# A change to a kernel

A Trainium2 kernel in raw Bass for eight cores. Each change is traced through the code before it is run; then its result is given, and at the end why.

## The inputs

From the reference program:

~~~python
kernel_name = 'mk_hybrid_d1_jaxref_1024_02ed6e'
~~~

The reference program's inputs, by name, type and shape, before any split over the cores:

~~~text
L0_attn_a_x: float32 [16, 2048, 1024]
L0_attn_a_Wq: float32 [1024, 1024]
L0_attn_a_bq: float32 [1024]
L0_attn_a_Wk: float32 [1024, 1024]
L0_attn_a_bk: float32 [1024]
L0_attn_a_Wv: float32 [1024, 1024]
L0_attn_a_bv: float32 [1024]
L0_attn_a_Wo: float32 [1024, 1024]
L0_attn_b_Wq: float32 [1024, 1024]
L0_attn_b_Wk: float32 [1024, 1024]
L0_attn_b_Wv: float32 [1024, 1024]
L0_attn_b_Wo: float32 [1024, 1024]
L0_attn_b_bo: float32 [1024]
L0_ffn_Wp1: float32 [1024, 128]
L0_ffn_bp1: float32 [128]
L0_ffn_Wp2: float32 [128, 8]
L0_ffn_bp2: float32 [8]
L0_ffn_W1: float32 [8, 1024, 2048]
L0_ffn_b1: float32 [8, 2048]
L0_ffn_W2: float32 [8, 2048, 1024]
L0_ffn_b2: float32 [8, 1024]
L0_ffn_Wo: float32 [1024, 1024]
L0_ffn_bo: float32 [1024]
~~~

## The kernel

This version passes the check below. Parts that the changes do not touch are left out, as marked.

~~~python
import numpy as np
from contextlib import ExitStack
import concourse.bass as bass
import concourse.mybir as mybir
from concourse.bass_utils import run_bass_kernel_spmd
from concourse.bass_core_rust import IndirectOffsetOnAxis
F32 = mybir.dt.float32
BF16 = mybir.dt.bfloat16
I32 = mybir.dt.int32
ALU = mybir.AluOpType
AX = mybir.AxisListType
AF = mybir.ActivationFunctionType
B, S, D = 16, 2048, 1024
H, HD = 16, 64
NSEQ = 2
NT = S // 128
NG = S // 512
# ... lines 18 to 22 left out
SCALE_B = float(64 ** -0.25)
# ... lines 24 to 28 left out
SEMS = (
# ... lines 30 to 37 left out
    "lna",
# ... lines 39 to 41 left out
    "tr",
    "tra",
# ... lines 44 to 51 left out
    "ones",
    "wks", "wr0", "wr1",
    "vmm",
    "vev",
    "qmh",
    "qmm",
    "qev",
    "st",
    "ex",
    "pvh",
    "pv",
    "nev",
    "nrm",
    "omh",
    "om",
    "res",
    "xl",
    "rl0", "rl1", "rl2", "rl3", "bo3",
    "rpe",
    "rac",
    "rdv",
    "rpl",
# ... lines 74 to 80 stand in the diff
    "rev",
    "prep",
    "padd",
    "bq_",
    "bk_",
    "bv_",
    "qsm",
    "qex",
    "qn",
    "qt",
    "qte",
    "kst",
    "kex",
    "vcp",
    "ks",
    "ksd",
    "ctx",
    "cne",
    "att",
    "aev",
    "az",
)
class Table:
# ... lines 104 to 110 left out
    def N(self, sem, key=None, by=1):
        self.n[sem] = self.n.get(sem, 0) + by
        if key is not None:
            self.at[sem, key] = self.n[sem]
        return by
    def V(self, sem, key):
        return self.at[sem, key] if self.known else self.at.get((sem, key), 1)
    def last(self, sem):
        return self.n[sem]
def emit(nc, T):
    N, V, last = T.N, T.V, T.last
# ... lines 122 to 138 left out
    sm = {name: es.enter_context(nc.semaphore(name)) for name in SEMS}
# ... lines 140 to 209 left out
    def layer(n, w1, w2, wo, h, xnT, rs, bo, xn, xt, more):
# ... lines 211 to 216 left out
        f.xnT = [put(xnT[i], f"f_xnT{n}{i}", [128, NCH, 512], BF16) for i in range(2)]
# ... lines 218 to 220 left out
        f.xt = put(xt, f"f_xt{n}", [128, 8, D])
        f.r1 = put(more, f"r1_{n}", [128, 4])
        return f
    F_ = {1: layer(1, (0, 64), (136, 48), 32, 96, (152, 112), 120, 128, 132, 160, 192),
          3: layer(3, (0, 64), (32, 48), 96, 128, (120, 112), 144, 152, 156, 160, 192)}
    def router_place(tag, off, off_w):
# ... lines 227 to 238 left out
        r.lg = sb(f"lg_{tag}", [128, NEXP])
# ... lines 240 to 252 left out
    b_xne = put(44, "b_xne", [128, D], BF16)
    b_xn = put(152, "b_xn", [128, 2, D], BF16)
    b_xnT = put(156, "b_xnT", [128, 2, NCH, 128], BF16)
    qsub = put(160, "qsub", [128, D])
    eq = sb("eq", [128, 2, D], BF16)
# ... lines 258 to 266 left out
    mx16 = sb("mx16", [128, H])
    sm16 = sb("sm16", [128, H])
    kk = sb("kk", [128, 2, NCH])
    rk = sb("rk", [128, 2, NCH])
    def extra(j):
        return (j - 9) // 2 if j in (9, 11, 13, 15) else None
    def b_slot(k):
        return (k + 4) % 6
    wide = [es.enter_context(nc.psum_tensor(f"wide{i}", [128, 2, 512], F32)) for i in range(2)]
    bank = [es.enter_context(nc.psum_tensor(f"bank{i}", [128, 512], F32)) for i in range(4, 8)]
    half = [wide[0][:, 0, :], wide[0][:, 1, :], wide[1][:, 0, :], wide[1][:, 1, :]] + [b[:] for b in bank]
    def flip(i):
        return half[i].bitcast(BF16).rearrange("p (c t) -> p c t", c=NCH)
# ... lines 280 to 290 left out
    def stats_at(s, ci):
        t0 = 4 if s == 0 else 8
        tt = flip_at(s, ci)
        return ([t0, t0 + 1] if ci == 0 else []) + ([tt + 2] if tt is not None and tt + 2 < NT else [])
# ... lines 295 to 298 left out
    def ln_sem(s, t):
        return "lnv" if s == 1 and t < 8 else "lna"
    def pool_init(g):
# ... lines 302 to 305 left out
        for b in range(NG):
            g.wait_ge(sm["const"], last("const"))
            g.memset(poff[32 * b:32 * b + 32, :], float(512 * b)).then_inc(sm["const"], N("const"))
        g.wait_ge(sm["const"], last("const"))
# ... lines 310 to 313 left out
        g.wait_ge(sm["const"], last("const"))
        g.iota(pos[:], pattern=[[1, 512]], base=0, channel_multiplier=0, allow_small_or_imprecise_dtypes=True)
        g.wait_ge(sm["const"], last("const"))
# ... lines 317 to 321 left out
        g.wait_ge(sm["const"], last("const"))
# ... lines 323 to 338 left out
        g.memset(lnk[:], float(-np.log(SCALE_B)))
# ... lines 340 to 345 left out
    def pool_rstd(g, key):
# ... lines 347 to 349 left out
        g.wait_ge(sm["lnr"], last("lnr"))
        g.tensor_tensor(rn[:, i, 0:1], rn[:, i, 0:1], mhalf[:, 0:1], ALU.pow).then_inc(sm["lnr"], N("lnr"))
        g.wait_ge(sm["lnr"], last("lnr"))
# ... lines 353 to 359 left out
    def pool_attn_a(g, n):
        for s in range(NSEQ):
# ... lines 362 to 366 left out
            for g_ in range(NG):
                if s == 1 and g_ == 1:
                    pool_router_ones(g, 1, 0)
                for c in range(NCH):
# ... lines 371 to 378 left out
                    if s == 0 and c == 7:
                        if g_ == 0:
                            load_w(g, n, "wq", w_q, dr["aWqT"])
                        elif g_ == 1:
# ... lines 383 to 385 left out
                        elif g_ == 2:
# ... lines 387 to 395 left out
            if s == 1:
                g.wait_ge(sm["rdv"], V("rdv", (1, 0, "idx")))
# ... lines 398 to 425 left out
    def gather_w1(g, n, s, cs):
        for c in cs:
            g.indirect_dma_start(F_[n].w1[s][:, c, :], None, dr["fW1"][:],
# ... lines 429 to 433 left out
    def gather_w2(g, n, s, cs):
        for c in cs:
            if c >= 8:
                g.wait_ge(sm[f"g2{c % 8}"], V(f"g2{c % 8}", (n, s, c - 8)))
            g.indirect_dma_start(F_[n].w2[s][c // 8][:, c % 8, :], None, dr["fW2"][:],
# ... lines 439 to 446 left out
    def pool_router(g, n, s):
        r = R_[n, s]
        g.wait_ge(sm["rdv"], V("rdv", (n, s, "var")))
        g.tensor_tensor(r.var[:], r.var[:], mhalf[:, 0:1], ALU.pow).then_inc(sm["rpl"], N("rpl", (n, s, "rstd")))
    def pool_ffn(g, n):
        f = F_[n]
# ... lines 453 to 458 left out
        for G in range(2 * NG):
# ... lines 460 to 464 left out
            elif n == 1:
# ... lines 466 to 470 left out
            for tl in range(4):
# ... lines 472 to 475 left out
                g.tensor_add(f.xt[:, k % 8, :], f.xt[:, k % 8, :], f.bo[:]).then_inc(sm["padd"], N("padd", (n, k)))
            if G == 1:
                pool_router(g, n, 1)
                g.wait_ge(sm["rdv"], V("rdv", (n, 1, "idx")))
# ... lines 480 to 492 left out
    def pool_attn_b(g, n):
        nj = NSEQ * NT
        for k in range(nj - 5, nj):
            stored(g, (1, k))
        g.memset(cn[:], 0.0).then_inc(sm["az"], N("az", (n, "cn")))
        for j in range(nj):
# ... lines 499 to 502 left out
            g.wait_ge(sm["lna"], V("lna", (n, j)))
# ... lines 504 to 509 left out
            g.wait_ge(sm["qsm"], V("qsm", (n, j, "rec")))
            if j > 1:
                g.wait_ge(sm["qt"], V("qt", (n, j - 2)))
            g.tensor_tensor(qn_[:, j % 2, :].rearrange("p (h d) -> p h d", h=H),
                            eq[:, j % 2, :].rearrange("p (h d) -> p h d", h=H),
                            sm16[:, :, None].broadcast_to([128, H, HD]), ALU.mult
                            ).then_inc(sm["qn"], N("qn", (n, j)))
            if j + 2 < nj:
                pool_rstd(g, (n, j + 2))
            if extra(j + 1) is not None:
                pool_rstd(g, (3, extra(j + 1)))
# ... lines 521 to 523 left out
            if i == 0:
                g.wait_ge(sm["rdv"], V("rdv", (3, 0, "idx")))
            if 0 <= i < 4:
                gather_w1(g, 3, 0, range(2 * i, 2 * i + 2))
            elif 4 <= i < 8:
                gather_w2(g, 3, 0, range(2 * i - 8, 2 * i - 6))
            elif i == 8:
                g.wait_ge(sm["bq_"], V("bq_", (n, nj - 1, 1)))
# ... lines 532 to 541 left out
    def store_x(sy, n, key, src, s, t):
        i = stores[0] % 4
        if stores[0] >= 4:
            sy.wait_ge(sm[f"sd{i}"], last(f"sd{i}"))
# ... lines 546 to 548 left out
    def stored(sy, key):
        i = T.at.get(("slot", key), 0)
        sy.wait_ge(sm[f"sd{i}"], V(f"sd{i}", key))
    def all_stored(sy):
        for i in range(4):
            sy.wait_ge(sm[f"sd{i}"], last(f"sd{i}"))
# ... lines 555 to 560 left out
    def store_o(sy, s, t):
        sy.wait_ge(sm["res"], V("res", (0, s, t, 1)))
# ... lines 563 to 573 left out
    def sp_attn_a(sy, n):
        sy.dma_start(bq_c[:], dr["abq_fm"][:]).then_inc(sm["bq"], N("bq", n, 16))
        sy.dma_start(bk_c[:], dr["abk_fm"][:]).then_inc(sm["bk"], N("bk", n, 16))
        for t in range(NT):
            if t > 3:
                sy.wait_ge(sm["lna"], V("lna", (n, 0, t - 4)))
# ... lines 580 to 583 left out
        for s in range(NSEQ):
            for t in range(12):
                if t > 0:
                    stored(sy, (0, s, t - 1))
                elif s == 0:
                    sy.wait_ge(sm["lna"], V("lna", (n, 0, 12)))
                load_o(sy, s, t)
                for r in (2 * (t - 8), 2 * (t - 8) + 1):
                    if t >= 8 and s == 0:
                        if r > 0:
                            sy.wait_ge(sm["lnv"], V("lnv", (n, 1, r - 1)))
                        else:
                            sy.wait_ge(sm["lna"], V("lna", (n, 0, 13)))
                        load_kv(sy, 1, r)
                    elif t >= 8 and r < 4:
# ... lines 599 to 602 left out
            if s == 0:
# ... lines 604 to 610 left out
                stored(sy, (0, s, 11))
# ... lines 612 to 615 left out
                stored(sy, (0, s, 12))
                load_o(sy, s, 15)
                store_o(sy, s, 13)
                stored(sy, (0, s, 13))
# ... lines 620 to 625 left out
                for t in range(10, NT):
                    sy.wait_ge(sm["lna"], V("lna", (n, 1, t - 2)))
                    load_kv(sy, 1, t)
                sy.wait_ge(sm["lna"], V("lna", (n, 1, NT - 2)))
            else:
                stored(sy, (0, s, 11))
# ... lines 632 to 634 left out
                for k in range(4):
                    load_x(sy, 1, (1, k), f"ld{k + 4}", F_[1].xt[:, k, :], 0, k)
# ... lines 637 to 641 left out
    def flip_x(sy, n, k):
        f = F_[n]
        sy.wait_ge(sm["lna"], V("lna", (n, k)))
        sy.dma_start_transpose(f.xnT[k // 4 % 2][:, :, k % 4 * 128:(k % 4 + 1) * 128], f.xn[:, k % 2, :]
                               ).then_inc(sm[f"xt{k % 4}"], N(f"xt{k % 4}", (n, k), 16))
    def f_ld(k):
        return f"ld{(k + 4) % 8}"
    def sp_ffn(sy, n):
        f = F_[n]
# ... lines 651 to 653 left out
        else:
            sy.wait_ge(sm["lna"], V("lna", (2, NSEQ * NT - 1)))
        sy.dma_start(f.bo[:], dr["fbo"][0:1, :].partition_broadcast(128)).then_inc(sm["bo3"], N("bo3", n, 16))
        nk = NSEQ * NT
        for k in range(0 if n == 3 else 4, 8):
            load_x(sy, n, (n, k), f_ld(k), f.xt[:, k % 8, :], k // NT, k % NT)
        load_router(sy, n, 1)
        for k in range(4, 8):
            flip_x(sy, n, k)
        for k in range(nk):
            sy.wait_ge(sm["res"], V("res", (n, k, 1)))
            store_x(sy, n, (n, k), f.xt[:, k % 8, :], k // NT, k % NT)
            if k + 8 < nk:
                stored(sy, (n, k))
                load_x(sy, n, (n, k + 8), f_ld(k + 8), f.xt[:, k % 8, :], (k + 8) // NT, (k + 8) % NT)
            if k % 4 == 3:
                for kk in range(k + 5, min(k + 9, nk)):
                    flip_x(sy, n, kk)
            if k == nk - 5 and n == 1:
                sy.wait_ge(sm["rdv"], V("rdv", (n, 1, "idx")))
                sy.dma_start(bbo_bc[:], dr["bbo"][0:1, :].partition_broadcast(128)).then_inc(sm["bo"], N("bo", 2, 16))
                sy.wait_ge(sm["hm"], V("hm", (n, 2 * NG - 1, NFC - 1)))
                for j in range(2):
                    load_b(sy, 2, j)
# ... lines 678 to 693 stand in the diff
                    sy.wait_ge(sm["lna"], V("lna", (3, e - 1)))
                stored(sy, (n, e))
                load_x(sy, 3, (3, "pre", e), "ldp", b_xe[:], 0, e)
            if k == NT:
                stored(sy, (n, NT - 1))
                load_router(sy, 3, 0)
    def sp_program(sy):
        sp_attn_a(sy, 0)
        sp_ffn(sy, 1)
        sp_attn_b(sy, 2)
        sp_ffn(sy, 3)
        all_stored(sy)
    def pe_flip(t, src, bk, sem, key):
        for c in range(NCH):
            ins = t.transpose(flip(bk)[:, c, :], src[:, c * 128:(c + 1) * 128], ident[:])
        ins.then_inc(sm[sem], N(sem, key))
    def slot_x(s, g_):
        return ring5[(3 * s + g_) % 5]
    def slot_q(s, g_):
        return ring5[(3 * s + 4 + g_) % 5]
    def pe_a_flip(t, n, s, tt):
        t.wait_ge(sm["lna"], V("lna", (n, s, tt)))
        if tt > 1 and ln_sem(s, tt - 2) == "lna":
            t.wait_ge(sm["tra"], V("tra", (n, s, tt - 2)))
        elif s > 0:
            t.wait_ge(sm["res"], V("res", (n, 0, NT - 1, tt % 2)))
            t.wait_ge(sm["trd"], V("trd", (n, s, 7)))
        pe_flip(t, xn_of[0 if s else tt % 2][:], 6 + tt % 2, "tr", (n, s, tt))
    def pe_early_flip(t, sem_key):
        t.wait_ge(sm["lnv"], V("lnv", sem_key))
        pe_flip(t, a_xn[:], 6, "tr", sem_key)
    def pe_router(t, n, s, step, bk):
# ... lines 726 to 730 left out
        elif step == 1:
            t.wait_ge(sm["rdv"], V("rdv", (n, s, "sq")))
            ins = t.matmul(half[bk][:, 8:16], r.ones[:], r.xq[:], start=True, stop=True)
        elif step == 2:
            t.wait_ge(sm["rdv"], V("rdv", (n, s, "xl")))
# ... lines 736 to 739 left out
        else:
            t.wait_ge(sm["rdv"], V("rdv", (n, s, "gcb")))
# ... lines 742 to 777 left out
    def pe_last_out(t, n, s, u):
        if u == 0:
            t.wait_ge(sm["nrm"], V("nrm", (s, NG * NCH - 1)))
        else:
            uu = (NG - 1) * 8 + u - 2
            t.wait_ge(sm["res"], V("res", (n, s, uu // 2, uu % 2)))
# ... lines 784 to 786 left out
    def pe_v(t, n, s, i, after):
        g_, tl, hf = i // 8, i // 2 % 4, i % 2
        if after is not None:
# ... lines 790 to 798 left out
    def pe_attn_a(t, n, s):
# ... lines 800 to 811 left out
        for g_ in range(NG):
            if ln_sem(s, g_ * 4 + 3) == "lna":
                t.wait_ge(sm["tra"], V("tra", (n, s, g_ * 4 + 3)))
            for c in range(NCH):
# ... lines 816 to 821 left out
                if tt is not None:
# ... lines 823 to 830 left out
        for j, i in enumerate(vo):
            if s == 1 and j < 2:
                continue
            if s == 1 and j == 2:
                t.wait_ge(sm["rdv"], V("rdv", (1, 0, "idx")))
# ... lines 836 to 851 left out
        def value_halves(i, rg):
            hp, kc = i // 16 % 8, i % 16
            if rg != turn[0]:
                t.wait_ge(sm["pvh"], last("pvh"))
# ... lines 856 to 878 left out
        def query_half(qg, r, k):
# ... lines 880 to 882 left out
            if k == 8:
                t.wait_ge(sm["qmh"], last("qmh"))
# ... lines 885 to 890 left out
        def out_half(qg, r, k):
# ... lines 892 to 894 left out
            if k == 0:
# ... lines 896 to 898 left out
                else:
                    u = (qg - 1) * 8 + r - 1
                    t.wait_ge(sm["res"], V("res", (n, s, u // 2, u % 2)))
            if k in (7, 15):
                t.wait_ge(sm["omh"], last("omh"))
# ... lines 904 to 928 left out
        for i in range(n_st):
            kc = i % 16
            if i + 2 >= n_st:
                t.wait_ge(sm["ex"], V("ex", (s, i)))
                between(i)
                for j in ([i - 1] if kc == 14 else [i - 1, i]):
                    values_whole(j)
                continue
            held = {0: [], 1: [], 2: [], 3: [i - 3, i - 2], 4: [i - 2, i - 1], 15: [i - 1, i]}.get(kc, [i - 1])
            if kc > 3:
                value_halves(held[0], turn[0])
            if kc == 4:
                value_halves(held[1], turn[0])
            t.wait_ge(sm["ex"], V("ex", (s, i)))
            if kc == 15:
                value_halves(held[1], turn[0])
            scores(i + 2)
            between(i)
            if kc == 2:
                value_halves(i - 2, turn[0])
                value_halves(i - 1, turn[0])
            for j in held:
                value_halves(j, 1 - turn[0])
            if held:
                turn[0] = 1 - turn[0]
    def pe_hidden(t, n, G, fc):
# ... lines 955 to 961 stand in the diff
            else:
                for k in range(G * 4, G * 4 + 4):
                    t.wait_ge(sm[f"xt{k % 4}"], V(f"xt{k % 4}", (n, k)))
        if fc > 1 or G > 0:
            t.wait_ge(sm["hev"], V("hev", (n, G, fc - 2) if fc > 1 else (n, G - 1, NFC - 2 + fc)))
        for c in range(NCH):
            if fc == 0 and G % NG == 0:
                t.wait_ge(sm[f"g1{c}"], V(f"g1{c}", (n, s)))
            ins = t.matmul(half[fc % 2], f.w1[s][:, c, fc * 128:(fc + 1) * 128], f.xnT[G % 2][:, c, :],
                           start=(c == 0), stop=(c == NCH - 1))
        ins.then_inc(sm["hm"], N("hm", (n, G, fc)))
    def pe_ffn(t, n, done):
        f = F_[n]
        for G in range(2 * NG):
            s = G // NG
            for fc in range(done if G == 0 else 0, NFC):
                pe_hidden(t, n, G, fc)
                if G == 0 and n == 1 and 4 <= fc < 12:
                    pe_last_out(t, 0, 1, fc - 4)
            for jc in range(NCH):
                if jc > 1 or G > 0:
                    t.wait_ge(sm["rev"], V("rev", (n, G, jc - 2) if jc > 1 else (n, G - 1, NCH - 2 + jc)))
                for fc in range(NFC):
                    if jc == 0:
                        t.wait_ge(sm["hev"], V("hev", (n, G, fc)))
                        if G % NG == 0:
                            t.wait_ge(sm[f"g2{fc % 8}"], V(f"g2{fc % 8}", (n, s, fc)))
                    ins = t.matmul(half[2 + jc % 2], f.w2[s][fc // 8][:, fc % 8, jc * 128:(jc + 1) * 128], f.h[:, fc, :],
                                   start=(fc == 0), stop=(fc == NFC - 1))
                ins.then_inc(sm["rm"], N("rm", (n, G, jc)))
                if G == 1 and jc % 2 == 0:
# ... lines 993 to 1001 stand in the diff
                if G > 0 or u > 1:
                    t.wait_ge(sm["res"], V("res", (n, k - 1, hf)))
                if G == 1 and u == 0:
                    t.wait_ge(sm["rdv"], V("rdv", (n, 1, "lg")))
                for jc in range(NCH):
                    if u == 0:
                        t.wait_ge(sm["rev"], V("rev", (n, G, jc)))
                        if G == 0 and jc % 4 == 0:
                            t.wait_ge(sm[f"wo{jc // 4}"], V(f"wo{jc // 4}", n))
# ... lines 1011 to 1021 stand in the diff
        att8 = half[4].rearrange("p (c t) -> p c t", c=NCH)
        ks8 = half[4][:, 0:16].rearrange("p (c b) -> p c b", c=NCH)
        def proj(j, w, wname, b0, sem):
            for hf in range(2):
                for cc in range(NCH):
                    if j == 0 and cc % 4 == 0:
                        t.wait_ge(sm[f"{wname}{cc // 4}"], V(f"{wname}{cc // 4}", n))
                    ins = t.matmul(half[b0 + hf], b_xnT[:, j % 2, cc, :], w[:, cc, hf * 512:(hf + 1) * 512],
                                   start=(cc == 0), stop=(cc == NCH - 1))
                ins.then_inc(sm[sem], N(sem, (n, j, hf)))
        def attend(j, b):
            u = j % NT * 2 + b
            if u == 0:
                return
            t.wait_ge(sm["cne"], V("cne", (n, j, b)))
            if b == 0:
                t.wait_ge(sm["qte"], V("qte", (n, j)))
                t.wait_ge(sm["ksd"], V("ksd", (n, j, "rd")))
            elif u > 1:
                t.wait_ge(sm["aev"], V("aev", (n, j, 0)))
            else:
                t.wait_ge(sm["qte"], V("qte", (n, j)))
                t.wait_ge(sm["ksd"], V("ksd", (n, j, "rd")))
            for c in range(NCH):
                ins = t.matmul(att8[:, c, :], cn[:, b, c, :], qts[:, j % 2, c, b * 64:(b + 1) * 64],
                               start=(c == 0), stop=(c == NCH - 1), skip_group_check=True)
            ins.then_inc(sm["att"], N("att", (n, j, b)))
        def context(j, b):
            u = j % NT * 2 + b
            if u == 2 * NT - 1:
                return
            r = slice(b * 64, b * 64 + 64)
            if b == 0:
                t.wait_ge(sm["vcp"], V("vcp", (n, j, 1)))
            if u == 0 and j > 0:
                t.wait_ge(sm["cne"], V("cne", (n, j - 1, 1)))
            for c in range(NCH):
                ins = t.matmul(C[c // 4][:, c % 4, :], kp[r, j % 2, c * 128:(c + 1) * 128],
                               vb[r, j % 2, c * 128:(c + 1) * 128], start=(u == 0 and c % 4 == 0), stop=True,
                               skip_group_check=True, tile_position=(b * 64, 0))
            ins.then_inc(sm["ctx"], N("ctx", (n, j, b)))
# ... lines 1063 to 1074 stand in the diff
                    t.wait_ge(sm["aev"], V("aev", (n, p - 1, 1)))
                for c in range(NCH):
                    ins = t.matmul(ks8[:, c, :], kp[:, p % 2, c * 128:(c + 1) * 128], mask2[:],
                                   start=(c == 0), stop=(c == NCH - 1), skip_group_check=True)
                ins.then_inc(sm["ks"], N("ks", (n, p)))
            if j < nj:
                if j > 1:
                    t.wait_ge(sm["res"], V("res", (n, j - 2, 1)))
                proj(j, x_k, "wk", 6, "bk_")
            else:
                pe_hidden(t, 3, 0, 0)
                pe_hidden(t, 3, 0, 1)
# ... lines 1087 to 1096 stand in the diff
                t.wait_ge(sm["qsm"], V("qsm", (n, j, "sub")))
                proj(j, x_v, "wv", 0, "bv_")
            else:
                pe_hidden(t, 3, 0, 2)
                pe_hidden(t, 3, 0, 3)
# ... lines 1102 to 1115 stand in the diff
            if p >= 0:
                if j < nj:
                    t.wait_ge(sm["kst"], V("kst", (n, j, "out")))
                t.wait_ge(sm["aev"], V("aev", (n, p, 1)))
                if p % NT == 0:
                    t.wait_ge(sm["az"], V("az", (n, p)))
                for hf in range(2):
                    for c in range(NCH):
                        if p == 0 and c % 4 == 0:
                            t.wait_ge(sm[f"wo{c // 4}"], V(f"wo{c // 4}", n))
                        ins = t.matmul(half[6 + hf], af[:, p % 2, c, :], x_o[:, c, hf * 512:(hf + 1) * 512],
                                       start=(c == 0), stop=(c == NCH - 1))
                    ins.then_inc(sm["om"], N("om", (n, p, hf)))
    def pe_program(t):
        t.wait_ge(sm["const"], V("const", "first"))
        t.matmul(half[0][:, 0:1], frow[:], one1[0:1, :], start=True, stop=True).then_inc(sm["frq"], N("frq", "col"))
        for s in range(NSEQ):
            pe_attn_a(t, 0, s)
        pe_ffn(t, 1, 0)
        pe_attn_b(t, 2)
        pe_ffn(t, 3, 6)
    def dve_tables(v, part):
        def step(ins, key=None):
            ins.then_inc(sm["tab"], N("tab", key))
            v.wait_ge(sm["tab"], last("tab"))
# ... lines 1141 to 1159 left out
    def dve_stats(v, key, x, ld, ldkey):
# ... lines 1161 to 1165 left out
        v.wait_ge(sm["lns"], last("lns"))
        v.bn_aggr(mv[:, i, :], st6[:, i % 8, :, :]).then_inc(sm["lns"], N("lns", key))
    def dve_early(v, key, prev, ld, ldkey):
        dve_stats(v, key, x_buf[1], ld, ldkey)
        if prev:
            v.wait_ge(sm["tr"], V("tr", prev))
# ... lines 1172 to 1175 left out
    def dve_early_out(v, key, dst):
        v.wait_ge(sm["tr"], V("tr", key))
        v.tensor_copy(dst, flip(6)).then_inc(sm["trd"], N("trd", key))
# ... lines 1179 to 1181 left out
    def dve_rotate(v, key, psem, bk, dst):
# ... lines 1183 to 1186 left out
        v.wait_ge(sm["rope"], last("rope"))
# ... lines 1188 to 1190 left out
    def dve_rotate_own(v, key, dst):
# ... lines 1192 to 1194 left out
        v.wait_ge(sm["shf"], last("shf"))
        v.tensor_tensor(rt2_a, rt2_a, sin_t[:, g_ * 512:(g_ + 1) * 512], ALU.mult
                        ).then_inc(sm["rope"], N("rope", (key, "t2")))
        v.wait_ge(sm["rope"], last("rope"))
# ... lines 1199 to 1202 left out
    def dve_residual(v, s, u, bk):
# ... lines 1204 to 1209 left out
        v.tensor_tensor(x, x, half[bk], ALU.add).then_inc(sm["res"], N("res", (0, s, tt, hf)))
# ... lines 1211 to 1217 left out
    def dve_attn_a(v, n, s):
# ... lines 1219 to 1231 left out
        for g_ in range(NG):
            sl = slice(g_ * 512, (g_ + 1) * 512)
            for c in range(NCH):
# ... lines 1235 to 1239 left out
                if s == 1 and (g_, c) in ((1, 2), (1, 7), (2, 4), (3, 3)):
                    dve_router(v, 1, 0, ((1, 2), (1, 7), (2, 4), (3, 3)).index((g_, c)), 4)
# ... lines 1242 to 1254 left out
        def normalize(i):
            dst = slot_q(s, i // 8)[:, i % 8, :]
            v.wait_ge(sm["nev"], last("nev"))
            v.tensor_copy(pv_s[0:64, :], pv_x[64:128, 0, :])
            v.tensor_copy(pv_s[64:128, :], pv_x[0:64, 1, :]).then_inc(sm["nrm"], N("nrm"))
            v.wait_ge(sm["nrm"], last("nrm"))
            v.reciprocal(pv_s[:], pv_s[:]).then_inc(sm["nrm"], N("nrm"))
            v.wait_ge(sm["nrm"], last("nrm"))
# ... lines 1263 to 1274 left out
        for i in range(NG * NCH + 1):
            qg, r = i // 8, i % 8
            if i > 0:
# ... lines 1278 to 1286 left out
                if early is not None:
                    dve_early_out(v, (n, 1, early) if s == 0 else (1, early),
                                  slot_x(1, early // 4)[:, :, early % 4 * 128:(early % 4 + 1) * 128] if s == 0 else
                                  F_[1].xnT[0][:, :, early * 128:(early + 1) * 128])
# ... lines 1291 to 1293 left out
            elif qg == NG - 1 and r < 4:
                dve_early(v, (1, r), (1, r - 1) if r > 0 else (n, 1, NT - 1), "ldp", (1, "pre", r))
    def dve_router(v, n, s, part, bk):
        r = R_[n, s]
        def step(ins, key=None):
            ins.then_inc(sm["rdv"], N("rdv", key and (n, s, key)))
            v.wait_ge(sm["rdv"], last("rdv"))
        if part != 2:
            v.wait_ge(sm["rpe"], V("rpe", (n, s, part)))
        if part == 0:
            step(v.reduce_sum(r.mean[:], half[bk][:, 0:8], axis=AX.X), "sum")
            step(v.tensor_scalar_mul(r.mean[:], r.mean[:], 1.0 / D))
            step(v.tensor_scalar(r.xl[:], r.xl[:], r.mean[:], None, ALU.subtract))
            step(v.tensor_mul(r.xq[:], r.xl[:], r.xl[:]), "sq")
        elif part == 1:
            step(v.reduce_sum(r.var[:], half[bk][:, 8:16], axis=AX.X), "sum2")
            step(v.tensor_scalar(r.var[:], r.var[:], 1.0 / D, EPS_LN, ALU.mult, ALU.add), "var")
            v.wait_ge(sm["rpl"], V("rpl", (n, s, "rstd")))
            step(v.tensor_scalar(r.xl[:], r.xl[:], r.var[:], None, ALU.mult), "xl")
        elif part == 2:
            v.wait_ge(sm["rac"], V("rac", (n, s)))
            step(v.tensor_copy(r.gateb[:], r.gate[:].broadcast_to([128, 128])), "gcb")
        else:
            v.wait_ge(sm["rl3"], V("rl3", (n, s)))
            step(v.tensor_add(r.lg[:], half[bk][:, 24:32], r.bp2[:]), "lg")
            step(v.reduce_max(r.mx[:], r.lg[:], axis=AX.X))
            step(v.tensor_scalar(r.oh[:], r.lg[:], r.mx[:], None, ALU.is_ge))
            step(v.tensor_mul(r.oh[:], r.oh[:], rev8[:]))
            step(v.reduce_max(r.sel[:], r.oh[:], axis=AX.X))
            step(v.tensor_scalar(r.sel[:], r.sel[:], -1.0, float(NEXP), ALU.mult, ALU.add))
            v.tensor_scalar_mul(r.base[:, 0:1], r.sel[:], float(D))
            v.tensor_scalar_mul(r.base[:, 1:2], r.sel[:], float(FF))
            step(v.tensor_scalar_mul(r.base[:, 2:3], r.sel[:], 128.0))
            v.tensor_scalar(idxw1[:, s, :], grid[:, 0:NCH], r.base[:, 0:1], None, ALU.add)
            v.tensor_scalar(idxw2[:, s, :], grid[:], r.base[:, 1:2], None, ALU.add)
            step(v.tensor_scalar(idxb[:, s:s + 1], grid[:, 0:1], r.base[:, 2:3], None, ALU.add), "idx")
    def dve_ffn(v, n):
        f = F_[n]
# ... lines 1332 to 1336 left out
        for G in range(2 * NG):
            for tl in range(4):
                k = G * 4 + tl
                if G + 1 < 2 * NG:
                    dve_stats(v, (n, k + 4), f.xt[:, (k + 4) % 8, :], f_ld(k + 4), (n, k + 4))
                if G > 0:
                    v.wait_ge(sm["lna"], V("lna", (n, k)))
# ... lines 1344 to 1348 left out
                v.wait_ge(sm["prep"], last("prep"))
                x = f.xt[:, k % 8, :]
                v.tensor_scalar(x, x, f.r1[:, tl:tl + 1], rn[:, i, 1:2], ALU.mult, ALU.add
                                ).then_inc(sm["prep"], N("prep", (n, k)))
            if G == 1:
                for tl in range(4):
                    dve_router(v, n, 1, tl, 4)
# ... lines 1356 to 1358 left out
            for u in range(8):
                k, hf = G * 4 + u // 2, u % 2
                x = f.xt[:, k % 8, hf * 512:(hf + 1) * 512]
                v.wait_ge(sm["padd"], V("padd", (n, k)))
                v.wait_ge(sm["om"], V("om", (n, k, hf)))
                v.scalar_tensor_tensor(x, half[4 + hf], 0.3, x, ALU.mult, ALU.add
                                       ).then_inc(sm["res"], N("res", (n, k, hf)))
    def dve_attn_b(v, n):
        nj = NSEQ * NT
        ks8 = half[4][:, 0:16].rearrange("p (c b) -> p c b", c=NCH)
        qv = wide[0][:].rearrange("p a (h d) -> p (a h) d", d=HD)
        q3 = qsub[:].rearrange("p (h d) -> p h d", h=H)
        kps = [half[6], half[7]]
        def residual(j):
            v.wait_ge(sm["padd"], V("padd", (n, j)))
            for hf in range(2):
                x = b_xt[:, b_slot(j), hf * 512:(hf + 1) * 512]
                v.wait_ge(sm["om"], V("om", (n, j, hf)))
                v.tensor_tensor(x, x, half[6 + hf], ALU.add).then_inc(sm["res"], N("res", (n, j, hf)))
        stored(v, (1, nj - 8))
        stored(v, (1, nj - 6))
        for j in range(nj + 2):
# ... lines 1381 to 1386 stand in the diff
                v.wait_ge(sm["ksd"], last("ksd"))
                v.wait_ge(sm["ks"], V("ks", (n, p)))
                v.tensor_tensor(kk[:, 1, :], kk[:, 0, :], ks8[:, :, 0], ALU.add).then_inc(sm["ksd"], N("ksd"))
                v.wait_ge(sm["ksd"], last("ksd"))
                v.reciprocal(rk[:], kk[:]).then_inc(sm["ksd"], N("ksd"))
                v.wait_ge(sm["ksd"], last("ksd"))
                v.tensor_tensor(kk[:, 0, :], kk[:, 0, :], ks8[:, :, 1], ALU.add
                                ).then_inc(sm["ksd"], N("ksd", (n, p, "rd")))
                v.wait_ge(sm["qt"], V("qt", (n, p)))
                for b in range(2):
                    ins = v.tensor_tensor(qts[:, p % 2, :, b * 64:(b + 1) * 64], flip(5)[:, :, b * 64:(b + 1) * 64],
# ... lines 1398 to 1405 stand in the diff
                for hf in range(2):
# ... lines 1407 to 1421 stand in the diff
                        stored(v, (1, k))
                for hf in range(2):
# ... lines 1424 to 1429 stand in the diff
            e = extra(j + 1)
            if e is not None:
                dve_stats(v, (3, e), b_xe[:], "ldp", (3, "pre", e))
    def dve_program(v):
        for s in range(NSEQ):
            dve_attn_a(v, 0, s)
        dve_ffn(v, 1)
        dve_attn_b(v, 2)
        dve_ffn(v, 3)
    def act_sines(a):
        a.wait_ge(sm["tab"], V("tab", "ang"))
        a.activation(tsh[:], ang[:], AF.Sin, scale=0.5).then_inc(sm["sin"], N("sin", "half"))
        a.activation(tcs[:, 1, :], ang[:], AF.Sin).then_inc(sm["sin"], N("sin", "sin"))
    def act_tables(a, b):
        for i in (2 * b, 2 * b + 1):
            a.wait_ge(sm["frq"], V("frq", i))
            a.copy((cos_t, sin_t)[i % 2][:, b * 512:(b + 1) * 512], half[4 + i % 2]
                   ).then_inc(sm["sin"], N("sin", i))
    def act_ln(a, key, x, dst):
        i = place(key)
        a.wait_ge(sm["lnr"], V("lnr", key))
        a.activation(dst, x, AF.Identity, bias=rn[:, i, 1:2], scale=rn[:, i, 0:1]
                     ).then_inc(sm["lna"], N("lna", key))
    def act_router(a, n, s, bk):
# ... lines 1454 to 1456 left out
        a.activation(r.gate[:], half[bk][:, 16:17], AF.Gelu, bias=r.bp1[:]).then_inc(sm["rac"], N("rac", (n, s)))
    def act_attn_a(a, n, s):
        def tile(tt):
            if s > 0 or tt > 1:
                a.wait_ge(sm["tr"], V("tr", (n, s, tt - 1 if s else tt - 2)))
            act_ln(a, (n, s, tt), x_buf[ln_buf(s, tt)], xn_of[0 if s else tt % 2][:])
        def flip_out(tt):
            a.wait_ge(sm["tr"], V("tr", (n, s, tt)))
            a.copy(slot_x(s, tt // 4)[:, :, tt % 4 * 128:(tt % 4 + 1) * 128], flip(6 + tt % 2)
                   ).then_inc(sm["tra"], N("tra", (n, s, tt)))
# ... lines 1467 to 1476 left out
        if s == 0:
            tile(0)
            for tt in range(4):
                if tt < 3:
                    tile(tt + 1)
                flip_out(tt)
# ... lines 1483 to 1486 left out
        for g_ in range(NG):
            for c in range(NCH):
# ... lines 1489 to 1492 left out
                if tt is not None:
                    flip_out(tt)
# ... lines 1495 to 1500 left out
        for i in range(NG * NCH * NT):
# ... lines 1502 to 1504 left out
            a.activation(e_of[i % 5], wide[i % 2][:].rearrange("p a b -> p (a b)"), AF.Exp, scale=INV_SCALE_A
                         ).then_inc(sm["ex"], N("ex", (s, i)))
    def act_hidden(a, n, G, fc):
        s = G // NG
        a.wait_ge(sm["hm"], V("hm", (n, G, fc)))
        a.activation(F_[n].h[:, fc, :], half[fc % 2], AF.Gelu, bias=b1f[:, s, fc:fc + 1]
                     ).then_inc(sm["hev"], N("hev", (n, G, fc)))
    def act_ffn(a, n, done):
        f = F_[n]
        def tile(k):
            if k > 5:
                a.wait_ge(sm[f"xt{(k - 2) % 4}"], V(f"xt{(k - 2) % 4}", (n, k - 2)))
            act_ln(a, (n, k), f.xt[:, k % 8, :], f.xn[:, k % 2, :])
        for G in range(2 * NG):
# ... lines 1519 to 1525 left out
                if fc in (7, 15) and 0 < G < 2 * NG - 1:
                    tile((G + 1) * 4 + fc // 8)
            if G % NG == 0:
                a.wait_ge(sm["gb2"], V("gb2", (n, s)))
            if G > 0:
                a.wait_ge(sm["om"], V("om", (n, G * 4 - 1, 1)))
            for jc in range(NCH):
                a.wait_ge(sm["rm"], V("rm", (n, G, jc)))
                a.activation(f.rs[:, jc, :], half[2 + jc % 2], AF.Identity, bias=b2f[:, s, jc:jc + 1]
                             ).then_inc(sm["rev"], N("rev", (n, G, jc)))
                if G == 0:
                    if jc == 1:
                        tile(4)
                        tile(5)
                    if jc in (4, 5):
                        tile(jc + 2)
                elif G + 1 < 2 * NG:
                    if jc in (2, 4):
                        tile((G + 1) * 4 + jc // 2 + 1)
                    if G == 1 and jc == 4:
                        act_router(a, n, 1, 4)
                elif n == 1 and jc in (3, 5):
# ... lines 1548 to 1563 stand in the diff
            pj, pb = (j, 0) if b else (j - 1, 1)
            a.wait_ge(sm["ctx"], V("ctx", (n, pj, pb)))
            if j % NT * 2 + b > 2 or j >= NT:
                a.wait_ge(sm["att"], V("att", (n, j - 1, b) if (j - 1) % NT * 2 + b > 0 else (n, j - 2, b)))
            else:
                a.wait_ge(sm["az"], V("az", (n, "cn")))
            for hh in range(2):
                r = slice(hh * 64, hh * 64 + 64)
                ins = a.copy(cn[r, b, :, r], wide[1][r, :, :].rearrange("p a (c e) -> p (a c) e", c=4)[:, :, r])
            ins.then_inc(sm["cne"], N("cne", (n, j, b)))
        def attention_out(j, b):
            if j % NT * 2 + b == 0:
                return
            a.wait_ge(sm["att"], V("att", (n, j, b)))
# ... lines 1578 to 1584 stand in the diff
                a.wait_ge(sm["gb1"], V("gb1", (3, 0)))
                act_hidden(a, 3, 0, 0)
                act_hidden(a, 3, 0, 1)
# ... lines 1588 to 1606 stand in the diff
                else:
# ... lines 1608 to 1613 stand in the diff
                for hf in range(2):
                    a.wait_ge(sm["bv_"], V("bv_", (n, j, hf)))
                    a.copy(vb[:, j % 2, hf * 512:(hf + 1) * 512], half[hf]).then_inc(sm["vcp"], N("vcp", (n, j, hf)))
# ... lines 1617 to 1634 stand in the diff
                act_hidden(a, 3, 0, 5)
    def act_program(a):
        for s in range(NSEQ):
            act_attn_a(a, 0, s)
        act_ffn(a, 1, 0)
        act_attn_b(a, 2)
        act_ffn(a, 3, 6)
    with nc.Block() as block:
        @block.tensor
        def _(e):
            pe_program(e)
        @block.vector
        def _(e):
            dve_program(e)
        @block.scalar
        def _(e):
            act_program(e)
        @block.gpsimd
        def _(e):
            pool_program(e)
        @block.sync
        def _(e):
# ... lines 1657 to 1686 left out
def kernel(**inputs):
# ... lines 1688 to 1691 left out
    res = run_bass_kernel_spmd(nc, in_maps, core_ids=list(range(ncores)))
    out = np.empty((B, S, D), dtype=np.float32)
    for core in range(ncores):
        out[core * NSEQ:(core + 1) * NSEQ] = np.asarray(res.results[core]["yout"]).reshape(NSEQ, S, D)
    return out
~~~

## The check

Each version is built for the chip and then run in the instruction-level simulator with its race detector on. The run must end, and the outputs must be finite and agree with the reference within bounds. A version can fail by a data race, a semaphore race, a deadlock, NaN or inf, wrong values, a read of memory that it has not written, or a refusal by the build. The simulator fills memory that was never written with NaN and refuses most reads of bytes that still belong to an earlier tile.

## Change 1, to the kernel above

~~~diff
--- before.py
+++ after.py
@@ -74,7 +74,7 @@
     "g10", "g11", "g12", "g13", "g14", "g15", "g16", "g17",
     "g20", "g21", "g22", "g23", "g24", "g25", "g26", "g27",
     "gb1", "gb2",
-    "xt0", "xt1", "xt2", "xt3",
+    "xt0", "xt1", "xt2", "xt3", "xe0", "xe1", "xe2", "xe3",
     "hm",
     "hev",
     "rm",
@@ -678,16 +678,36 @@
                 sy.wait_ge(sm["rm"], V("rm", (n, 2 * NG - 1, NCH - 1)))
                 for j in range(2, 6):
                     load_b(sy, 2, j)
+                for j in range(2):
+                    flip_b(sy, 2, j)
     def load_b(sy, n, j):
         load_x(sy, n, (n, j), f"ld{b_slot(j)}", b_xt[:, b_slot(j), :], j // NT, j % NT)
+    def flip_b(sy, n, j):
+        sy.wait_ge(sm["lna"], V("lna", (n, j)))
+        if j > 1:
+            sy.wait_ge(sm["bv_"], V("bv_", (n, j - 2, 1)))
+        sy.dma_start_transpose(b_xnT[:, j % 2, :, :], b_xn[:, j % 2, :]
+                               ).then_inc(sm[f"xt{j % 4}"], N(f"xt{j % 4}", (n, j), 16))
+    def flip_e(sy, e):
+        sy.wait_ge(sm["lna"], V("lna", (3, e)))
+        sy.dma_start_transpose(F_[3].xnT[0][:, :, e * 128:(e + 1) * 128], b_xne[:]
+                               ).then_inc(sm[f"xe{e}"], N(f"xe{e}", (3, e), 16))
     def sp_attn_b(sy, n):
         nk = NSEQ * NT
-        for k in range(nk):
+        for j in range(1, nk + 2):
+            k = j - 2
+            if 1 < j + 1 < nk:
+                flip_b(sy, n, j + 1)
+            if k < 0:
+                continue
             sy.wait_ge(sm["res"], V("res", (n, k, 1)))
             store_x(sy, n, (n, k), b_xt[:, b_slot(k), :], k // NT, k % NT)
             if k + 6 < nk:
                 stored(sy, (n, k))
                 load_b(sy, n, k + 6)
+            e = extra(j)
+            if e is not None:
+                flip_e(sy, e)
             e = extra(k + 3)
             if e is not None:
                 if e > 0:
@@ -955,7 +975,8 @@
         f, s = F_[n], G // NG
         if fc == 0:
             if G == 0 and n == 3:
-                t.wait_ge(sm["tra"], V("tra", (3, 3)))
+                for e in range(4):
+                    t.wait_ge(sm[f"xe{e}"], V(f"xe{e}", (3, e)))
                 t.wait_ge(sm["vcp"], V("vcp", (2, NSEQ * NT - 1, 1)))
             elif G == 0:
                 t.wait_ge(sm["trd"], V("trd", (n, 3)))
@@ -993,9 +1014,6 @@
                     if jc == 0:
                         t.wait_ge(sm["res"], V("res", (n, 3, 0)))
                     pe_router(t, n, 1, jc // 2, 4)
-            if G == 2 * NG - 1 and n == 1:
-                t.wait_ge(sm["res"], V("res", (0, 1, NT - 1, 1)))
-                b_flip(t, 2, 0)
             for u in range(8):
                 tl, hf = u // 2, u % 2
                 k = G * 4 + tl
@@ -1011,11 +1029,6 @@
                     ins = t.matmul(half[4 + hf], f.rs[:, jc, tl * 128:(tl + 1) * 128],
                                    f.wo[:, jc, hf * 512:(hf + 1) * 512], start=(jc == 0), stop=(jc == NCH - 1))
                 ins.then_inc(sm["om"], N("om", (n, k, hf)))
-    def b_flip(t, n, j):
-        t.wait_ge(sm["lna"], V("lna", (n, j)))
-        if j > 1:
-            t.wait_ge(sm["qte"], V("qte", (n, j - 2)))
-        pe_flip(t, b_xn[:, j % 2, :], 6 if j == 0 else 5, "tr", (n, j))
     def pe_attn_b(t, n):
         nj = NSEQ * NT
         C = [wide[1][:, 0, :].rearrange("p (c e) -> p c e", c=4), wide[1][:, 1, :].rearrange("p (c e) -> p c e", c=4)]
@@ -1063,12 +1076,17 @@
         for j in range(nj + 1):
             p = j - 1
             if j < nj:
-                t.wait_ge(sm["tra"], V("tra", (n, j)))
+                t.wait_ge(sm[f"xt{j % 4}"], V(f"xt{j % 4}", (n, j)))
                 if j > 0:
                     t.wait_ge(sm["vcp"], V("vcp", (n, j - 1, 1)))
                 proj(j, x_q, "wq", 0, "bq_")
             if p >= 0:
                 t.wait_ge(sm["qn"], V("qn", (n, p)))
+                routed = p - NT - 3
+                if routed == 2:
+                    t.wait_ge(sm["rac"], V("rac", (3, 0)))
+                elif 0 <= routed < 4:
+                    t.wait_ge(sm["rdv"], V("rdv", (3, 0, ("sum", "sum2", "", "lg")[routed])))
                 pe_flip(t, qn_[:, p % 2, :], 5, "qt", (n, p))
                 t.wait_ge(sm["kst"], V("kst", (n, p, "out")))
                 if p > 0:
@@ -1087,10 +1105,7 @@
             if p >= 0:
                 attend(p, 0)
                 context(p, 0)
-            e, step = extra(j), j - NT - 3
-            if e is not None:
-                t.wait_ge(sm["lna"], V("lna", (3, e)))
-                pe_flip(t, b_xne[:], 5, "tr", (3, e))
+            step = j - NT - 3
             if 0 <= step < 4:
                 pe_router(t, 3, 0, step, 5)
             if j < nj:
@@ -1102,14 +1117,6 @@
             if p >= 0:
                 attend(p, 1)
                 context(p, 1)
-            if e is not None:
-                t.wait_ge(sm["tra"], V("tra", (3, e)))
-            if step == 2:
-                t.wait_ge(sm["rac"], V("rac", (3, 0)))
-            elif 0 <= step < 4:
-                t.wait_ge(sm["rdv"], V("rdv", (3, 0, ("sum", "sum2", "", "lg")[step])))
-            if j + 1 < nj:
-                b_flip(t, n, j + 1)
             if j == nj:
                 pe_hidden(t, 3, 0, 4)
                 pe_hidden(t, 3, 0, 5)
@@ -1381,6 +1388,9 @@
             p = j - 1
             if j >= 2:
                 residual(j - 2)
+            if j < nj:
+                v.wait_ge(sm["bq_"], V("bq_", (n, j, 1)))
+                v.reduce_max(mx16[:], qv, axis=AX.X).then_inc(sm["qsm"], N("qsm"))
             if 0 <= p < nj:
                 if p % NT == 0:
                     v.memset(kk[:, 0, :], EPS_B / SCALE_B).then_inc(sm["ksd"], N("ksd"))
@@ -1398,8 +1408,6 @@
                                           rk[:, b, :][:, :, None].broadcast_to([128, NCH, 64]), ALU.mult)
                 ins.then_inc(sm["qte"], N("qte", (n, p)))
             if j < nj:
-                v.wait_ge(sm["bq_"], V("bq_", (n, j, 1)))
-                v.reduce_max(mx16[:], qv, axis=AX.X).then_inc(sm["qsm"], N("qsm"))
                 v.wait_ge(sm["qsm"], last("qsm"))
                 v.tensor_tensor(q3, qv, mx16[:, :, None].broadcast_to([128, H, HD]), ALU.subtract
                                 ).then_inc(sm["qsm"], N("qsm", (n, j, "sub")))
@@ -1407,15 +1415,6 @@
                     v.wait_ge(sm["bk_"], V("bk_", (n, j, hf)))
                     v.tensor_scalar_min(kmin[:, hf * 512:(hf + 1) * 512], kps[hf], 0.0
                                         ).then_inc(sm["kst"], N("kst", (n, j, "min")))
-                if j - NT in (3, 4, 5, 6):
-                    dve_router(v, 3, 0, j - NT - 3, 5)
-                v.wait_ge(sm["qex"], V("qex", (n, j)))
-                if j > 0:
-                    v.wait_ge(sm["qn"], V("qn", (n, j - 1)))
-                v.reduce_sum(sm16[:], eq[:, j % 2, :].rearrange("p (h d) -> p h d", h=H), axis=AX.X
-                             ).then_inc(sm["qsm"], N("qsm"))
-                v.wait_ge(sm["qsm"], last("qsm"))
-                v.reciprocal(sm16[:], sm16[:]).then_inc(sm["qsm"], N("qsm", (n, j, "rec")))
                 v.wait_ge(sm["kex"], V("kex", (n, j)))
                 if j == 0:
                     for k in range(nj - 4, nj):
@@ -1424,6 +1423,15 @@
                     sl = slice(hf * 512, (hf + 1) * 512)
                     ins = v.scalar_tensor_tensor(kp[:, j % 2, sl], kps[hf], 0.0, ek[:, sl], ALU.max, ALU.add)
                 ins.then_inc(sm["kst"], N("kst", (n, j, "out")))
+                v.wait_ge(sm["qex"], V("qex", (n, j)))
+                if j > 0:
+                    v.wait_ge(sm["qn"], V("qn", (n, j - 1)))
+                v.reduce_sum(sm16[:], eq[:, j % 2, :].rearrange("p (h d) -> p h d", h=H), axis=AX.X
+                             ).then_inc(sm["qsm"], N("qsm"))
+                v.wait_ge(sm["qsm"], last("qsm"))
+                v.reciprocal(sm16[:], sm16[:]).then_inc(sm["qsm"], N("qsm", (n, j, "rec")))
+                if j - NT in (3, 4, 5, 6):
+                    dve_router(v, 3, 0, j - NT - 3, 5)
             i = j + 2
             if i < nj:
                 dve_stats(v, (n, i), b_xt[:, b_slot(i), :], f"ld{b_slot(i)}", (n, i))
@@ -1548,16 +1556,11 @@
                     act_b_ln(a, 2, jc // 2 - 1)
     def act_b_ln(a, n, j):
         if j > 1:
-            a.wait_ge(sm["tr"], V("tr", (n, j - 2)))
+            a.wait_ge(sm[f"xt{(j - 2) % 4}"], V(f"xt{(j - 2) % 4}", (n, j - 2)))
         act_ln(a, (n, j), b_xt[:, b_slot(j), :], b_xn[:, j % 2, :])
     def act_attn_b(a, n):
         nj = NSEQ * NT
         att8 = half[4].rearrange("p (c t) -> p c t", c=NCH)
-        def flip_out(j):
-            a.wait_ge(sm["tr"], V("tr", (n, j)))
-            if j > 1:
-                a.wait_ge(sm["bv_"], V("bv_", (n, j - 2, 1)))
-            a.copy(b_xnT[:, j % 2, :, :], flip(6 if j == 0 else 5)).then_inc(sm["tra"], N("tra", (n, j)))
         def context_out(j, b):
             if j % NT * 2 + b == 0:
                 return
@@ -1578,7 +1581,6 @@
             if j > 1:
                 a.wait_ge(sm["om"], V("om", (n, j - 2, 1)))
             a.copy(af[:, j % 2, :, b * 64:(b + 1) * 64], att8).then_inc(sm["aev"], N("aev", (n, j, b)))
-        flip_out(0)
         for j in range(nj + 1):
             p = j - 1
             if j == nj:
@@ -1588,19 +1590,9 @@
             if p >= 0:
                 attention_out(p, 0)
                 context_out(p, 1)
-            e = extra(j)
-            if e is not None:
-                a.wait_ge(sm["tr"], V("tr", (3, e)))
-                a.copy(F_[3].xnT[0][:, :, e * 128:(e + 1) * 128], flip(5)).then_inc(sm["tra"], N("tra", (3, e)))
             if j - NT == 5:
                 act_router(a, 3, 0, 5)
             if j < nj:
-                a.wait_ge(sm["qsm"], V("qsm", (n, j, "sub")))
-                if j > 1:
-                    a.wait_ge(sm["qn"], V("qn", (n, j - 2)))
-                elif j == 0:
-                    stored(a, (1, nj - 7))
-                a.activation(eq[:, j % 2, :], qsub[:], AF.Exp, scale=SCALE_B).then_inc(sm["qex"], N("qex", (n, j)))
                 a.wait_ge(sm["kst"], V("kst", (n, j, "min")))
                 if j > 0:
                     a.wait_ge(sm["kst"], V("kst", (n, j - 1, "out")))
@@ -1608,6 +1600,14 @@
                     for k in range(nj - 4, nj):
                         stored(a, (1, k))
                 a.activation(ek[:], kmin[:], AF.Exp, scale=SCALE_B, bias=lnk[:]).then_inc(sm["kex"], N("kex", (n, j)))
+                a.wait_ge(sm["qsm"], V("qsm", (n, j, "sub")))
+                if j > 1:
+                    a.wait_ge(sm["qn"], V("qn", (n, j - 2)))
+                elif j == 0:
+                    stored(a, (1, nj - 7))
+                a.activation(eq[:, j % 2, :], qsub[:], AF.Exp, scale=SCALE_B).then_inc(sm["qex"], N("qex", (n, j)))
+                if p >= 0:
+                    attention_out(p, 1)
                 if j > 1:
                     a.wait_ge(sm["ks"], V("ks", (n, j - 2)))
                     a.wait_ge(sm["ctx"], V("ctx", (n, j - 2, 1 if (j - 2) % NT < NT - 1 else 0)))
@@ -1617,18 +1617,15 @@
             else:
                 act_hidden(a, 3, 0, 2)
                 act_hidden(a, 3, 0, 3)
-            if p >= 0:
                 attention_out(p, 1)
-                if j < nj and j % NT > 0:
-                    context_out(j, 0)
-            if j + 1 < nj:
-                flip_out(j + 1)
+            if p >= 0 and j < nj and j % NT > 0:
+                context_out(j, 0)
             if j + 2 < nj:
                 act_b_ln(a, n, j + 2)
             e = extra(j + 1)
             if e is not None:
                 if e > 0:
-                    a.wait_ge(sm["tr"], V("tr", (3, e - 1)))
+                    a.wait_ge(sm[f"xe{e - 1}"], V(f"xe{e - 1}", (3, e - 1)))
                 act_ln(a, (3, e), b_xe[:], b_xne[:])
             if j == nj:
                 act_hidden(a, 3, 0, 4)
~~~

### Trace

1. The diff in order.
 - SEMS: adds xe0 to xe3.
 - sp_ffn: after load_b for 2 to 5, flip_b(0) and flip_b(1).
 - flip_b and flip_e: DMA transposes b_xn → b_xnT (xt{j%4}) and b_xne → F_[3].xnT[0] (xe{e}).
 - sp_attn_b: loop j = 1..nk+1 with k = j-2; adds flip_b(j+1) and flip_e(extra(j)).
 - pe_hidden: waits xe0..3 in place of tra (3,3).
 - pe_ffn and pe_attn_b: b_flip removed; proj waits xt; router waits moved before pe_flip(qn).
 - dve_attn_b: reduce_max hoisted; kp computed before the sm16 sums; router moved to the end.
 - act_attn_b: flip_out removed; ek before eq; attention_out(p,1) moved before the vb copies; act_b_ln waits xt.

2. Semaphore counts on xt. In sp_ffn(1) keys (1,4)..(1,31) use xt{k%4}; then flip_b(2,0) increments xt0. Each is a DMA of 16. Could two increments be in flight on one semaphore? (1,28) on xt0: PE waits for it at G=7, fc=0. flip_b(0) is issued at k = 27, after a wait on `rm (1, 7, 7)`, which follows the G=7 hidden matmuls and their xt waits. So xt0 and xt1 are complete. In block B, flip_b(j+1) and flip_b(j-3) share a semaphore; flip_b(j+1) first waits bv_(j-1,1), whose matmul follows the wait for xt of j-1 on PE, and PE waited for j-3 earlier. Closed.

3. Then sp_ffn(3): flip_x(3,4) on xt0 comes after flip_b(28), which PE consumed. flip_x waits lna(3,4), and SP has passed res(2,31,1) by then. Closed.

4. Does sp_ffn(1)'s placement block? At k==27 (nk-5): flip_b(0) waits lna(2,0), which act_b_ln(2,0) gives in act_ffn at G=7: `elif n == 1 and jc in (3, 5): act_b_ln(a, 2, jc // 2 - 1)`, so j=0 at jc 3 and j=1 at jc 5. These come before rev jc 7. SP previously waited rm(1,7,7), which needs rev(7,5), that is after act's jc=5 evacuation. act_b_ln waits lnr, from Pool's rstd, which waits stats on ld of b_xt 0 and 1, loaded before the rm wait. No cycle: SP has stored up to k=27, then waits lna(2,1); ACT and Pool proceed without SP. Whether DVE computes the stats for (2,0) before later waits lies in left-out lines unchanged here.

5. Does flip_b(0) overwrite something live? b_xnT is at offset 156 for 2·8·128·2 = 4 KiB, to 160. Layer 1's xt is at 160 and xn at 128, bo 132, r1 192. Layer 1's tuple: w1 (0,64), w2 (136,48), wo 32, h 96, xnT (152,112), rs 120. w2[0] at 136 has NFC/2-sized halves: [128, 8, 1024] BF16 is 16 KiB, 136 to 152 for the first half. The units of put are KiB, as xnT is 8 KiB (8·512·2): 152 to 160. So f.xnT[0] covers 152..160, which holds b_xn (152..156) and b_xnT (156..160). xnT[0] is read by G even; the last is G=6. flip_b(0) after rm(7,7): G=6 hidden is done. xnT[1] at 112 for G=7. Closed. b_xn was already written there before.

6. Who else owned 156..160 with flips? flip_x for k=24..27 (G=6) wrote there; PE waited. Fine.

7. flip_b j=0 versus the second transpose stream. All dma_start_transpose are issued by SP, one stream; the Trainium skill's DMA page says a stream is the transposes issued from SP. Closed. Shape: destination [128, 8, 128] from [128, 1024] BF16, the same form as flip_x. flip_e: source b_xne [128,1024], destination F_[3].xnT[0][:, :, e*128:...], same form as flip_x. Legal.

8. F_[3].xnT[0] at 120..128. The old code wrote it through ACT at the same iterations; now SP writes in extra(j), j = 9, 11, 13, 15, after res(2, j-2). Layer 3 w2 at (32,48), wo 96 (16 KiB to 112), xnT (120,112). The previous occupant, layer 1's rs at 120 (8·512·2 = 8 KiB), was read by om (1,31,1) matmuls. SP's order: res(1,31) was waited in sp_ffn(1). Closed.

9. Loop sp_attn_b: j=1: flip_b(2), k=-1, continue. flip_b(2) waits lna(2,2), bv_(2,0,1). j=2: flip_b(3), which waits bv_(2,1,1); then res(2,0,1). j=31: j+1=32 is not < 32, skipped. j=33: k=31. extra(33) None. flip_b covers 2..31, complete.
 Does extra-related load lose its order? `e = extra(k + 3)` = extra(j+1): j+1=9, so j=8, k=6: load of pre 0. At j=9 flip_e(0). At j=10, load of pre 1 waits lna(3,0). Kept.

10. Deadlock question: flip_e(0) at j=9 waits lna(3,0), made by ACT at iteration j=8 (extra(9)): needs lnr(3,0) from Pool at Pool iteration 8, DVE stats(3,0) at DVE j=8, which needs ldp load issued by SP at j=8, after res(2,6,1). res(6) comes from DVE at its j=8 start. Before that SP at j=8 issued flip_b(9), waiting lna(2,9) (ACT j=7) and bv_(2,7,1). So SP at j=8 needs PE j=7 and DVE j=8 start. DVE j=8 end: stats. Pool iteration 8 then rstd. ACT end of 8: act_ln. PE j=9 needs xt of 9, already issued. SP j=9: flip_b(10) waits lna(2,10) from ACT j=8, bv_(8,1); res(7,1) at DVE j=9 start, needing om(7), issued by PE at j=8 end. No cycle.

11. PE iteration j: xt(j) → proj q → qn(p) → flip to bank 5 → kst(p,"out") and ks → proj k → attend(p,0) ... → proj v after qsm(j,"sub") → attend(p,1) → om. DVE iteration j: residual(j-2), then reduce_max, then ks(p), qt(p), sub(j), kst min(j), kp(j), sums, rec. PE's om(p) waits kst(j,"out"), DVE needs kex(j), ACT: kst min(j), ek. ACT before that: attention_out(p,0), context_out(p,1) waiting ctx(p,0) when b=1 (pj=j) and att(p-1,1). ok. ACT eq waits qsm sub(j), qn(j-2). ACT attention_out(p,1) waits att(p,1), then vb. PE attend(p,1) is after proj v(j), waits aev(p,0), cne(p,1): ACT context_out(p,1) needs ctx(p,0), done. proj v(j) writes banks 0 and 1, requires qsm sub; DVE reduce_max also read. No cycle through vb since att(p,1) does not wait for vcp(j).

12. WAR on b_xnT: proj q, k, v(j) all read slot j%2; flip_b(j+2) waits bv_(j,1), PE in order. b_xn slot: act_b_ln(j) waits xt(j-2) complete. b_xne: act_ln(3,e) waits xe(e-1). Closed.

13. qn into bank 5 with qt: pe_flip(qn p) overwrites bank 5, read earlier by DVE's qts for p-1: PE formerly had an order through b_flip's `qte (j-2)`. Now qte(p-1): attend(p-1,0) and attend(p-1,1) wait qte (n,p-1) when u>0; for u==0 attend(·,0) returns and attend(·,1) waits through `else`. So order holds. Router bank 5: step at j writes columns of bank 5 after attend(p,0), which waits qte(p); for u=0, p=16 means j=17, router starts at j=19. Closed. Router reads by DVE at end of iteration j; the next flip at p=j waits routed = j-19 key. Also step 3's lg. Fine.

14. Does the router deadlock or break with its later place? At j=19 DVE router part 0 waits rpe(0), by PE mid j=19; PE at j=20 waits rdv sum, before which it waits qn(19), made by Pool after rec(19), preceding the router. Step 1 waits sq, DVE does it at 19's end. Step 2 waits rdv xl at PE j=21; the DVE part 1 needs rpl from Pool: pool_router(3,0) waits rdv var; its spot is in left-out Pool lines. If Pool does it after its iteration-20 steps, including qn(20), DVE's rec(20) already came. Part 2 waits rac, ACT at its j=21 (j-NT==5) mid-iteration: before ek(21); act_router needs rpe step 2 from PE j=21, which needs proj k(21), xl. DVE at 21: kex(21) after act_router; no dependency back. Step 3 waits gcb at j=22, given at DVE 21's end. Closed.

15. Bank 4 and collisions: ks8 and att8. ks(p) waits aev(p-1,1); ACT now does it earlier. attend(p,0) waits ksd rd. Bank 6/7: proj k(j) waits res(j-2,1); DVE reads kps; om(p) after kst out(j). Banks 0/1: proj q waits vcp(j-1); q read by max and sub; v waits sub. Bank 6 formerly held b_flip(0): gone.

16. sm16 single buffer: rec(j) overwrites after qn(j-1); kept. qsub: DVE sub(j) rewrites it while ACT's eq(j-1) could be reading: previously ordered by qex(j-1) waited by DVE; still waited at j-1 later in DVE. mx16: hoisted reduce_max(j) overwrites mx16 after sub(j-1), which completed before qex(j-1). kmin(j): ek(j-1) done by kex. ek(j): ACT waits kst(j-1,out). kp(j) slot j%2 vs ks(j-2), ctx(j-2): previously implied by the DVE having waited ks(p=j-1) at this iteration; ctx(j-2) precedes ks(j-1) on PE. Closed.

17. At j=0, hoisted orders: qsub at 160 and eq waits kept (`stored`). DVE write of kp(0) has stored waits. vb(0), qn ditto unaltered. ACT's hoisted ek waits stored. Reduce of bank 0/1 at j=0: proj q(0) into wide[0] after layer 1; hev/act for hidden consumed before: PE's removed `res (0,1,15,1)`; at j=0 no wait on bank 0. hev(7,15) waited by PE in jc=0. Closed.
 Removed wait tra(2,0) implied ACT progress; at j=0 proj q writes only 0/1. proj k(0) into 6/7: last reader pe_last_out's residual res(0,1,15,1) formerly waited by PE at b_flip; pe_last_out's last units are read by DVE before dve_ffn or inside it; dve order: res(0,1,15,1) precedes res(1,·,·) in DVE program order, and PE waits res(1,30,1). Closed. Bank 5 flip qn(0): last om (1,31,1) reader res(1,31,1), DVE-ordered before qsm(0), whence qn(0). Closed.
 Bank 4's first use ks(0): reader res(1,31,0), same chain. wide[1] context(0,0): rev(7,6), rev(7,7) waited in out loop.

18. End: pe_hidden(3,0,0) at j=nj waits xe0..3 and vcp; writes bank 0. It replaces tra; b_xnT not involved. Layer 3's xnT[0] slots 0..3 by xe each 16. ACT at nj: act_hidden(2,3), attention_out(31,1), same place as before. ACT tile(4) in act_ffn(3): f.xn at 152 overlaps nothing pending (xn offset 156, b_xnT) after bv_(31). lna (3,4) follows hev. f.xn at 156 overwritten by ACT tile(4): readers of b_xnT are PE projections, complete by vcp(31). The flip_b write itself completed by xt wait. Closed.

19. Forecast. Each moved read and each DMA transpose is closed by a named wait; the riskiest new access is flip_b's write of b_xnT in the layer-1 xnT[0] bytes, closed by `rm (1, 7, 7)` and by bv_(j-2,1). The residual doubt is in the left-out Pool lines. The change is expected to pass.

Verdict before the run: it passes the check (chance of passing: 77 in 100).

### Result

The version passed the check. It also gave the right result on a Trainium2 chip.

## Why change 1 passed

A near version failed with a data race:

~~~text
PsumBankConflict: PSUM bank conflict (core 0): PE WRITE(bank5) and the earlier DVE READ(bank5) both use PSUM bank 5, partitions 0-31, and nothing orders them: the earlier instruction is DVE instruction #1698 and engine PE is only synchronized with DVE instructions through #1697.
Prior Instruction I-26289 : DVE TensorReduce out=[dt.float32@rmean_b_168_set:[[1, 128], [1, 1]]] in=[dt.float32@bank5_set:[[512, 128], [1, 8]]] op=AluOpType.add axis=AxisListType.X  update:S[rdv]++1
[cut]
~~~

From that version to this one:

~~~diff
--- before.py
+++ after.py
@@ -1083,4 +1083,9 @@
             if p >= 0:
                 t.wait_ge(sm["qn"], V("qn", (n, p)))
+                routed = p - NT - 3
+                if routed == 2:
+                    t.wait_ge(sm["rac"], V("rac", (3, 0)))
+                elif 0 <= routed < 4:
+                    t.wait_ge(sm["rdv"], V("rdv", (3, 0, ("sum", "sum2", "", "lg")[routed])))
                 pe_flip(t, qn_[:, p % 2, :], 5, "qt", (n, p))
                 t.wait_ge(sm["kst"], V("kst", (n, p, "out")))
~~~

Bank 5 is where the change could most easily have broken. `pe_router(t, 3, 0, step, 5)` writes it, `dve_router` reads it (ACT too, at step 2), and `pe_flip(t, qn_[:, p % 2, :], 5, "qt", (n, p))` overwrites it in the next PE iteration.

The old code waited for these readers at the end of the same PE iteration, before `b_flip`. Those waits are removed, and `dve_router` moves behind the `"rec"` reciprocal. At p = 19 PE's wait on `qn` implies, through Pool, only that DVE reached `"rec"`, which now precedes the router read.

`routed = p - NT - 3` closes the gap: at p = 19, 20, 21, 22 PE waits for `"sum"`, `"sum2"`, `rac` and `"lg"` before the flip.

The near version lacks exactly these lines. Its message names a DVE TensorReduce from bank 5 into `rmean_b_168`, the part 0 read `half[bk][:, 0:8]`, instruction #1698, with PE ordered only through #1697. That is likely the reciprocal, and the PE write is likely the qn flip of p = 19; the cut message prints neither. The rule, from the message: PE and DVE accesses to one bank and partitions need an order. The skill page calls such a collision a hardware error.

The trace in hindsight. The forecast was right. Step 13 decided it: "the next flip at p=j waits routed = j-19 key"; step 14 checked that these waits close no cycle. Step 5 is false in "xn at 128, bo 132": `layer` takes bo before xn, so layer 1 has bo 128 and xn 132. Step 18 is false in "f.xn at 152": layer 3 has bo 152 and xn 156, as the same step later says. Step 13 is false in a detail: for u > 1 `attend(p-1, 1)` waits for `aev`, not `qte`; the order still holds, because `attend(p-1, 0)` waits for `qte` before it in PE order. Steps 4, 14 and 17 rested on left-out lines for the DVE stats, the place of `pool_router` and the banks of `pe_last_out`; step 5 guessed the w2 halves. The pass settles these doubts for the simulated run; the right result on a chip is a separate run.

To carry over. When a reader of a PSUM bank is moved behind the signal that the bank's next writer waits for, check that the writer is still ordered after that reader, here by a wait on the reader's own semaphore, for each engine that reads.
